# A change to a kernel

A Trainium2 kernel in raw Bass. Each change is traced through the code before it is run; then its result is given, and at the end why.

## The inputs

From the reference program:

~~~python
kernel_name = 'mk_adj_preln_d4_adj_64_9318b7'
~~~

The reference program's inputs, by name, type and shape:

~~~text
x: float32 [4096, 64]
adj: float32 [4096, 4096]
L0_gnn_t: float32 [1]
L1_gnn_W: float32 [2, 128, 64]
L2_gnn_weight: float32 [64, 64]
L2_gnn_bias: float32 [64]
L3_gnn_t: float32 [1]
L3_gnn_B: float32 [64, 64]
L3_gnn_W1: float32 [65, 256]
L3_gnn_b1: float32 [256]
L3_gnn_W2: float32 [256, 64]
L3_gnn_b2: float32 [64]
~~~

## The kernel

This version passes the check below. Parts that the changes do not touch are left out, as marked.

~~~python
from contextlib import ExitStack
import numpy as np
import concourse.bass as bass
from concourse import mybir
ALU = mybir.AluOpType
ACT = mybir.ActivationFunctionType
AX_X = mybir.AxisListType.X
F32 = mybir.dt.float32
F16 = mybir.dt.float16
BF16 = mybir.dt.bfloat16
U16 = mybir.dt.uint16
P = 128
N = 4096
D = 64
NT = N // P
W = 512
NC = N // W
TQ = 4
NQ = NT // TQ
BLK = TQ * W
EPS = 1e-5
PRO_GROUPS = 4
L0, L1A, L1B, L2, L3 = range(5)
SPLIT_SWEEPS = (L0, L1A, L1B, L3)
CACHED = (0, 4)
RINGED = (1, 2, 3, 5, 6, 7)
NR = len(RINGED)
SCALE = 4096.0
UNSCALE = 1.0 / (SCALE * SCALE)
NEIGH = 100
BIT = 128.0
L2_UNSCALE = 2.0 ** (127 - NEIGH) / SCALE
XW = 2 * D + 2
COLS = {}
_at = 0
for _name, _n in (("wagg0", D), ("wx0", D), ("wagg1", D), ("wx1", D), ("l2w", D), ("bT", D), ("w1", 256),
                  ("w2", 2 * D), ("w1t", 2), ("b1", 2), ("t", 1), ("bias", D), ("b2", D),
                  ("ident", P), ("joinA", D + 1), ("joinB", D + 1)):
    COLS[_name] = (_at, _at + _n)
    _at += _n
NCOLS = _at
LN_STEPS = 5
EPI_LINKS = {L0: 4 + LN_STEPS, L1A: 0, L1B: LN_STEPS, L2: LN_STEPS, L3: LN_STEPS + 5}
def loaded(p):
    if p == L0:
        return list(range(NQ))
    return list(reversed(RINGED)) if p == L2 else list(RINGED)
def slot_use(p, s, q):
    first = q < 4 if p != L2 else q >= 4
    return 2 * s + (0 if first else 1)
def split_no(p, c, q):
    if p == L0:
        return NQ * c + q
    before = {L1A: 0, L1B: 1, L3: 2}[p]
    return NQ * NC + NR * NC * before + NR * c + RINGED.index(q)
def ring_no(p, c, q):
    return NR * (NC * SPLIT_SWEEPS.index(p) + c) + RINGED.index(q)
def nat_no(p, c, i=0):
    return {L0: c, L1A: 8 + c, L1B: 16 + 2 * c + i, L2: 32 + 2 * c + i, L3: 48 + 2 * c + i}[p]
def tr_no(p, c, i=0):
    return {L1A: c, L1B: 8 + 2 * c + i, L2: 24 + c, L3: 32 + 3 * c + i}[p]
def row_no(p, c):
    return {L0: c, L1B: 8 + c, L2: 16 + c, L3: 24 + c}[p]
def ready_no(p, c):
    return {L0: 0, L2: NC}[p] + c
def h_no(p, c):
    return {L0: 0, L1B: NC, L2: 2 * NC, L3: 3 * NC}[p] + c
def x_no(p, c):
    return NC * p + c
def norm_no(p, c):
    return PRO_GROUPS + {L0: 0, L1B: NC, L2: 2 * NC, L3: 3 * NC}[p] + c
def link_base(p, c):
    return PROLOGUE_LINKS + sum(NC * EPI_LINKS[k] for k in range(p)) + EPI_LINKS[p] * c
PROLOGUE_LINKS = PRO_GROUPS * (LN_STEPS + 2)
HT_ACT = {L0: None, L1A: None, L1B: 6, L2: 6, L3: 5}
HT_PE = {L0: None, L1A: None, L1B: 5, L2: 5, L3: 4}
def sweep_steps(eng, step, finish):
    for p in range(5):
        step(p, 0, 0, (p - 1, NC - 1, 1) if p else None)
        start = 1
        if p == L0:
            step(p, 1, 1, (p, 0, 0))
            step(p, 2, 0, (p, 1, 1))
            start = 3
        with eng.Fori(start, NC - 1, 2) as c:
            step(p, c, 1, (p, c - 1, 0))
            step(p, c + 1, 0, (p, c, 1))
        step(p, NC - 1, 1, (p, NC - 2, 0))
    finish((L3, NC - 1, 1))
def gnn_kernel(nc, x_in, adj_in, wts_in, tri_in, out):
    x1_d = nc.dram_tensor("x1_rows", (P, NT * D), F32, kind="Internal").ap()
    x2_d = nc.dram_tensor("x2_rows", (P, NT * D), F32, kind="Internal").ap()
    x3_d = nc.dram_tensor("x3_rows", (P, NT * D), F32, kind="Internal").ap()
    rows_from = {L0: x_in, L1B: x1_d, L2: x2_d, L3: x3_d}
    rows_to = {L0: x1_d, L1B: x2_d, L2: x3_d, L3: out}
    with ExitStack() as ctx:
        def sb(name, shape, dt):
            return ctx.enter_context(nc.sbuf_tensor(name, shape, dt))
        def psum(name, shape, dt):
            return ctx.enter_context(nc.psum_tensor(name, shape, dt))
        def sem(name):
            return ctx.enter_context(nc.semaphore(name))
        cache = sb("cache", [P, NC * 2 * 2 * BLK], F16)
        ring = sb("ring", [P, 2, 2 * BLK], F16)
        land = sb("land", [P, 4, BLK], F32)
        X = [sb(f"X{i}", [P, NT * XW], F16) for i in range(2)]
        wts = sb("wts", [P, NCOLS], F32)
        ident16 = sb("ident16", [P, P], F16)
        ones16 = sb("ones16", [P, D + 2], F16)
        triA = sb("triA", [P, P], BF16)
        triB = sb("triB", [P, P], BF16)
        accS = sb("accS", [P, W], F32)
        accBS = sb("accBS", [P, W], F32)
        natS = sb("natS", [P, 4 * (D + 1)], F32)
        xin = sb("xin", [P, 4 * D], F32)
        zS = sb("zS", [P, 4 * D], F32)
        tS = sb("tS", [P, 4 * D], F32)
        hS = sb("hS", [P, 4 * D], F32)
        rowsum = sb("rowsum", [P, NT], F32)
        st = sb("st", [P, 16], F32)
        var = sb("var", [P, 8], F32)
        rstd = sb("rstd", [P, 8], F32)
        power = sb("power", [P, 8], F32)
        scale = sb("scale", [P, 1], F32)
        hbias = sb("hbias", [P, 2], F32)
        uS = ring[:, 0, :].bitcast(BF16)
        wS = ring[:, 1, :]
        hidS = land[:, 0, :]
        yS = land[:, 0, 2 * W:2 * W + 4 * D]
        x_all = cache[:, 15 * 2 * BLK:16 * 2 * BLK].bitcast(F32)
        pro = cache[:, 14 * 2 * BLK:15 * 2 * BLK].bitcast(F32)
        tri_f = cache[:, 13 * 2 * BLK:14 * 2 * BLK].bitcast(F32)
        accA = psum("accA", [P, 2, W], F32)
        spare = psum("spare", [P, 4, W], F32)
        nat = psum("nat", [P, W], F32)
        tr = psum("tr", [P, W], F32)
        landed = [sem(f"landed{i}") for i in range(4)]
        wts_in_s, tri_in_s, x_in_s = sem("wts_in"), sem("tri_in"), sem("x_in")
        hi_ready = sem("hi_ready")
        split_ready = sem("split_ready")
        ring_done = sem("ring_done")
        acc_evac, accb_evac = sem("acc_evac"), sem("accb_evac")
        nat_done, nat_evac, nat_used = sem("nat_done"), sem("nat_evac"), sem("nat_used")
        tr_done, tr_evac = sem("tr_done"), sem("tr_evac")
        h_ready = sem("h_ready")
        x_ready = sem("x_ready")
# ... lines 147 to 153 left out
        u_ready = sem("u_ready")
        tri_done = sem("tri_done")
        w_ready = sem("w_ready")
        w_used = sem("w_used")
        def wt(name, rows=P, lo=0, hi=None):
            a, b = COLS[name]
            return wts[0:rows, a + lo:(b if hi is None else a + hi)]
        def chunk_tiles(x, c, lo, n):
            v = x[:, bass.ds(c * (4 * XW), 4 * XW)].rearrange("p (t w) -> p t w", w=XW)
            return v[:, :, lo:lo + n]
        def tile(x, t, lo, n):
            return x[:, t * XW + lo:t * XW + lo + n]
        def cached(c, q, part, k=0, n=TQ):
            return cache[:, bass.ds(c * (4 * BLK) + ((q // 4) * 2 + part) * BLK + k * W, n * W)]
        def ringed(r, part, k=0, n=TQ):
            return ring[:, r % 2, part * BLK + k * W:part * BLK + (k + n) * W]
        def rows4(t):
            return t[:, 0:4 * D].rearrange("p (t d) -> p t d", d=D)
        def spread(col):
            return col.rearrange("p (t o) -> p t o", o=1).to_broadcast([P, col.shape[1], D])
        def over_tiles(name):
            return wt(name).rearrange("p (o d) -> p o d", o=1).to_broadcast([P, 4, D])
        block = ctx.enter_context(nc.Block())
        @block.sync
        def _(sp):
            sp.dma_start(x_all, x_in).then_inc(x_in_s, 16)
            sp.dma_start(wts[:, :], wts_in).then_inc(wts_in_s, 16)
            sp.dma_start(tri_f[:, 0:2 * P], tri_in).then_inc(tri_in_s, 16)
            def step(p, c, par, before):
                qs = loaded(p)
                for i, q in enumerate(qs):
                    if p == L0:
                        if i >= 4:
                            sp.wait_ge(split_ready, split_no(p, c, q - 4) + 1)
                        elif not (isinstance(c, int) and c == 0):
                            sp.wait_ge(split_ready, split_no(p, c - 1, q + 4) + 1)
                    else:
                        if i >= 3:
                            pp, pc, pq = p, c, qs[i - 3]
                        elif isinstance(c, int) and c == 0:
                            pp, pc = p - 1, NC - 1
                            pq = [b for b in loaded(pp) if b % 4 == q % 4][-1]
                        else:
                            pp, pc, pq = p, c - 1, qs[i + 3]
                        if pp == L2:
                            sp.wait_ge(u_ready, NT * pc + NT - TQ * pq)
                        else:
                            sp.wait_ge(split_ready, split_no(pp, pc, pq) + 1)
                    sp.dma_start(land[:, q % 4, :], adj_in[bass.ds(c * (NQ * P) + q * P, P), :])\
                        .then_inc(landed[q % 4], 16)
            sweep_steps(sp, step, lambda before: None)
        @block.gpsimd
        def _(pool):
            def inverse_root(number, ntile):
                pool.wait_ge(var_ready, number + 1)
                nc.gpsimd.tensor_tensor(rstd[:, 0:ntile], var[:, 0:ntile], power[:, 0:ntile], ALU.pow)\
                    .then_inc(rstd_ready, 1)
            def split_rows(p, c):
                nxt = X[(p + 1) % 2]
                hi, lo = chunk_tiles(nxt, c, 2, D), chunk_tiles(nxt, c, 2 + D, D)
                if p == L0:
                    pool.wait_ge(h_ready, h_no(p, c) + 1)
                    v = rows4(hS)
                elif p == L1A:
                    pool.wait_ge(x_ready, PRO_GROUPS + x_no(p, c))
                    pool.wait_ge(nat_evac, nat_no(p, c, 0) + 1)
                    nc.gpsimd.tensor_tensor(yS[:, :], natS[:, 0:4 * D], scale[:, 0:1].to_broadcast([P, 4 * D]), ALU.mult)\
                        .then_inc(nat_used, 1)
                    pool.wait_ge(nat_used, nat_no(p, c, 0) + 1)
                    v = rows4(yS)
                else:
                    pool.wait_ge(nat_evac, nat_no(p, c, 1) + 1)
                    v = rows4(natS)
                nc.gpsimd.tensor_copy(hi, v).then_inc(hi_rows, 1)
                pool.wait_ge(hi_rows, x_no(p, c) + 1)
                nc.gpsimd.tensor_tensor(lo, v, hi, ALU.subtract)\
                    .then_inc(x_ready if p in (L0, L1A) else nat_used, 1)
            def epilogue(e):
                p, c, par = e
                if p != L1A:
                    inverse_root(norm_no(p, c), 4)
                if p != L3:
                    split_rows(p, c)
            def step(p, c, par, before):
                if before:
                    epilogue(before)
            nc.gpsimd.memset(power[:, :], -0.5).then_inc(power_ready, 1)
            nc.gpsimd.memset(scale[:, :], SCALE).then_inc(power_ready, 1)
            pool.wait_ge(power_ready, 2)
            for g in range(PRO_GROUPS):
                inverse_root(g, 8)
            sweep_steps(pool, step, epilogue)
        @block.scalar
        def _(act):
            def xin_read(p, c):
                if p == L0:
                    act.wait_ge(rows_used, c + 1)
                else:
                    act.wait_ge(nat_used, nat_no(p, c, 0) + 1)
            def epilogue(at, e):
                p, c, par = e
                if at == 0 and p in rows_from:
                    if not (isinstance(c, int) and c == 0):
                        xin_read(p, c - 1)
                    elif p != L0:
                        xin_read({L1B: L0, L2: L1B, L3: L2}[p], NC - 1)
                    act.dma_start(xin[:, :], rows_from[p][:, bass.ds(c * (4 * D), 4 * D)]).then_inc(rows_in, 16)
                if at == 1:
                    if p == L2:
                        act.wait_ge(w_used, 16 * (c + 1))
                    else:
                        act.wait_ge(ring_done, ring_no(p, c, NQ - 1) + 1)
                    if not (isinstance(c, int) and c == 0 and p == L0):
                        act.wait_ge(nat_done, nat_no(p, c, 0))
                    nc.scalar.activation(accS[:, :], accA[:, par, :], ACT.Copy,
                                         scale=L2_UNSCALE if p == L2 else UNSCALE).then_inc(acc_evac, 1)
                    if p == L0:
                        nc.scalar.activation(accBS[0:D + 2, :], spare[0:D + 2, par, :], ACT.Copy, scale=UNSCALE)\
                            .then_inc(accb_evac, 1)
                    if p in (L1A, L1B):
                        act.wait_ge(tr_done, tr_no(p, c, 0) + 1)
                        nc.scalar.activation(accBS[:, :], tr[:, 0:W // 2].bitcast(F16), ACT.Copy, scale=1.0 / SCALE)\
                            .then_inc(tr_evac, 1)
                if at == 3:
                    n = nat_no(p, c, 0)
                    act.wait_ge(nat_done, n + 1)
                    if not (isinstance(n, int) and n == 0):
                        act.wait_ge(nat_used, n)
                    width = 4 * (D + 1) if p == L0 else 4 * D
                    nc.scalar.activation(natS[:, 0:width], nat[:, 0:width],
                                         ACT.Tanh if p in (L1A, L1B) else ACT.Copy).then_inc(nat_evac, 1)
                if at == HT_ACT[p]:
                    i = 1 if p == L1B else 0
                    act.wait_ge(tr_done, tr_no(p, c, i) + 1)
                    nc.scalar.activation(accBS[0:D, :], tr[0:D, :], ACT.Copy).then_inc(tr_evac, 1)
                if at == 7 and p in (L1B, L2):
                    n = nat_no(p, c, 1)
                    act.wait_ge(nat_done, n + 1)
                    act.wait_ge(nat_used, n)
                    nc.scalar.activation(natS[:, 0:4 * D], nat[:, 0:4 * D], ACT.Copy, scale=SCALE)\
                        .then_inc(nat_evac, 1)
                if p == L3 and at in (6, 7):
                    h = at - 6
                    act.wait_ge(tr_done, tr_no(p, c, 1 + h) + 1)
                    nc.scalar.activation(hidS[:, h * W:(h + 1) * W], tr[:, :], ACT.Tanh, bias=hbias[:, h:h + 1])\
                        .then_inc(tr_evac, 1)
                if p == L3 and at == 7:
                    n = nat_no(p, c, 1)
                    act.wait_ge(nat_done, n + 1)
                    act.wait_ge(nat_used, n)
                    nc.scalar.activation(natS[:, 0:4 * D], nat[:, 0:4 * D], ACT.Copy).then_inc(nat_evac, 1)
                if at == 7 and p in rows_to:
                    if p == L1B:
                        act.wait_ge(nat_used, nat_no(p, c, 0) + 1)
                    elif p == L3:
                        act.wait_ge(nat_used, nat_no(p, c, 1) + 1)
                    else:
                        act.wait_ge(rows_ready, ready_no(p, c) + 1)
                    act.dma_start(rows_to[p][:, bass.ds(c * (4 * D), 4 * D)], zS[:, :]).then_inc(rows_out, 16)
            def main(p, c, par, b):
                if p == L2:
                    for pair in (2 * b, 2 * b + 1):
                        act.wait_ge(tri_done, 16 * c + pair + 1)
                        if pair >= 4 or not (isinstance(c, int) and c == 0):
                            act.wait_ge(w_used, 16 * c + pair - 3)
                        k = pair % 2
                        nc.scalar.activation(wS[:, (pair % 4) * 2 * W:(pair % 4 + 1) * 2 * W].bitcast(U16),
                                             spare[:, 2 * k:2 * k + 2, :].rearrange("p a b -> p (a b)"), ACT.Relu)\
                            .then_inc(w_ready, 1)
                    return
                q = b
                if q not in loaded(p):
                    return
                s = NC * p + c
                act.wait_ge(landed[q % 4], (slot_use(p, s, q) + 1) * 16)
                if p == L0 and q in CACHED:
                    hi = cached(c, q, 0)
                else:
                    n = ring_no(p, c, q)
                    if not (isinstance(n, int) and n < 2):
                        act.wait_ge(ring_done, n - 1)
                    if p == L3 and isinstance(c, int) and c == 0 and q == RINGED[1]:
                        act.wait_ge(w_used, 16 * NC)
                    hi = ringed(RINGED.index(q), 0)
                nc.scalar.activation(hi, land[:, q % 4, :], ACT.Copy, scale=SCALE).then_inc(hi_ready, 1)
            def step(p, c, par, before):
                early = p == L2 and isinstance(c, int) and c == 0
                if early:
                    for b in range(NQ):
                        epilogue(b, before)
                for b in range(NQ):
                    main(p, c, par, b)
                    if before and not early:
                        epilogue(b, before)
            def finish(before):
                for b in range(NQ):
                    epilogue(b, before)
                act.wait_ge(rows_out, 16 * 4 * NC)
            act.wait_ge(const_ready, 1)
            sweep_steps(act, step, finish)
        @block.vector
        def _(dve):
            class Links:
                def __init__(self, base):
                    self.base, self.n = base, 0
                def wait(self):
                    dve.wait_ge(link, self.base + self.n)
                def __call__(self, ins):
                    ins.then_inc(link, 1)
                    self.n += 1
                    self.wait()
            def centre(L, z, t, s0, ntile):
                zv, tv, qv = (a.rearrange("p (t d) -> p t d", d=D) for a in (z, t, s0))
                L(nc.vector.tensor_reduce(st[:, 0:ntile], zv, AX_X, ALU.add))
                L(nc.vector.scalar_tensor_tensor(out=tv, in0=spread(st[:, 0:ntile]), scalar=-1.0 / D, in1=zv,
                                                 op0=ALU.mult, op1=ALU.add))
                L(nc.vector.tensor_tensor(qv, tv, tv, ALU.mult))
            def variance(L, s0, ntile):
                L(nc.vector.tensor_reduce(st[:, 8:8 + ntile], s0.rearrange("p (t d) -> p t d", d=D), AX_X, ALU.add))
                nc.vector.tensor_scalar(var[:, 0:ntile], st[:, 8:8 + ntile], D * EPS, None, ALU.add)\
                    .then_inc(var_ready, 1)
            def norm_relu(L, t, h, ntile, number, scale):
                tv = t.rearrange("p (t d) -> p t d", d=D)
                dve.wait_ge(rstd_ready, number + 1)
                L(nc.vector.tensor_tensor(tv, tv, spread(rstd[:, 0:ntile]), ALU.mult))
                return nc.vector.tensor_scalar(h, t, 0.0, scale * float(np.sqrt(D)), ALU.max, ALU.mult)
            links = {}
            def epilogue(at, e):
# ... lines 382 to 384 left out
                L = links[0]
# ... lines 386 to 389 left out
                def sums_in():
                    dve.wait_ge(nat_evac, n0 + 1)
                def rows_in_sbuf():
                    dve.wait_ge(rows_in, (k + 1) * 16)
                def rows_written():
                    if not (isinstance(k, int) and k == 0):
                        dve.wait_ge(rows_out, k * 16)
                if p == L0:
                    n5 = natS[:, 0:4 * (D + 1)].rearrange("p (t d) -> p t d", d=D + 1)
                    here = X[L0 % 2]
                    if at == 3:
                        sums_in()
                        if not (isinstance(c, int) and c == 0):
                            dve.wait_ge(x_ready, PRO_GROUPS + c)
                        L(nc.vector.tensor_tensor(rows4(hS), chunk_tiles(here, c, 2, D),
                                                  chunk_tiles(here, c, 2 + D, D), ALU.add))
# ... lines 406 to 418 left out
                    if at == 5:
                        dve.wait_ge(rows_ready, ready_no(p, c) + 1)
                        centre(L, zS[:, :], tS[:, :], hS[:, :], 4)
                    if at == 6:
                        variance(L, hS[:, :], 4)
                    if at == 7:
                        norm_relu(L, tS[:, :], hS[:, :], 4, norm_no(p, c), SCALE).then_inc(h_ready, 1)
                elif p in (L1B, L2):
                    if at == 3:
# ... lines 428 to 430 left out
                        new = zS if p == L1B else tS
                        nc.vector.tensor_tensor(new[:, :], xin[:, :], natS[:, 0:4 * D], ALU.add).then_inc(nat_used, 1)
                        dve.wait_ge(nat_used, n0 + 1)
                        if p == L2:
                            nc.vector.tensor_tensor(rows4(zS), rows4(tS), over_tiles("bias"), ALU.add)\
                                .then_inc(rows_ready, 1)
                            dve.wait_ge(rows_ready, ready_no(p, c) + 1)
                        centre(L, zS[:, :], tS[:, :], hS[:, :], 4)
                    if at == 4:
# ... lines 440 to 442 left out
                else:
                    if at == 1:
                        rows_in_sbuf()
                        dve.wait_ge(tr_evac, tr_no(p, c, 0))
                        centre(L, xin[:, :], tS[:, :], hS[:, :], 4)
                    if at == 2:
# ... lines 449 to 451 left out
                    if at == 4:
# ... lines 453 to 458 left out
                        sums_in()
                        nc.vector.tensor_tensor(tS[:, :], xin[:, :], natS[:, 0:4 * D], ALU.add).then_inc(nat_used, 1)
                        dve.wait_ge(nat_used, n0 + 1)
                        L(nc.vector.tensor_tensor(tS[:, :], tS[:, :], yS[:, :], ALU.add))
                        L(nc.vector.tensor_tensor(rows4(yS), rows4(tS), over_tiles("b2"), ALU.add))
                    if at == 7:
                        rows_written()
                        dve.wait_ge(nat_evac, nat_no(p, c, 1) + 1)
                        nc.vector.tensor_tensor(zS[:, :], yS[:, :], natS[:, 0:4 * D], ALU.add).then_inc(nat_used, 1)
            def main(p, c, par, b):
                if p == L2:
                    q = NQ - 1 - b
                    if q not in CACHED:
                        dve.wait_ge(landed[q % 4], (slot_use(p, NC * p + c, q) + 1) * 16)
                    for i in range(TQ):
                        k = TQ - 1 - i
                        t = TQ * b + i
                        src = cached(c, q, 0, k, 1) if q in CACHED else land[:, q % 4, k * W:(k + 1) * W]
                        u = uS[:, (t % 8) * W:(t % 8 + 1) * W]
                        if t >= 8 or not (isinstance(c, int) and c == 0):
                            dve.wait_ge(tri_done, 16 * c + (t - 7) // 2 + 1)
                        if t == 0:
                            nc.vector.tensor_scalar(u, src, 0.0, None, ALU.not_equal).then_inc(u_ready, 1)
                        else:
                            dve.wait_ge(u_ready, NT * c + t)
                            prev = uS[:, ((t - 1) % 8) * W:((t - 1) % 8 + 1) * W]
                            nc.vector.scalar_tensor_tensor(out=u, in0=src, scalar=0.0, in1=prev,
                                                           op0=ALU.not_equal, op1=ALU.add).then_inc(u_ready, 1)
                    return
                q = b
                if q not in loaded(p):
                    return
                n = split_no(p, c, q)
                dve.wait_ge(hi_ready, n + 1)
                if p == L0 and q in CACHED:
                    hi, lo = cached(c, q, 0), cached(c, q, 1)
                else:
                    hi, lo = ringed(RINGED.index(q), 0), ringed(RINGED.index(q), 1)
                nc.vector.scalar_tensor_tensor(out=lo, in0=land[:, q % 4, :], scalar=SCALE, in1=hi,
                                               op0=ALU.mult, op1=ALU.subtract).then_inc(split_ready, 1)
            def step(p, c, par, before):
                early = p == L2 and isinstance(c, int) and c == 0
                first = p == L0 and isinstance(c, int) and c == 0
                if early:
                    for b in range(NQ):
                        epilogue(b, before)
                for b in range(NQ):
                    if first and b % 2 == 0:
                        prologue_group(b // 2)
                    main(p, c, par, b)
                    if before and not early:
                        epilogue(b, before)
            def finish(before):
                for b in range(NQ):
                    epilogue(b, before)
            def prologue_group(g):
                L = Links(g * (LN_STEPS + 2))
                n = 8 * D
                z, t, s0 = x_all[:, g * n:(g + 1) * n], pro[:, 0:n], pro[:, n:2 * n]
                centre(L, z, t, s0, 8)
                variance(L, s0, 8)
                L(norm_relu(L, t, s0, 8, g, SCALE))
                v = X[0][:, g * 8 * XW:(g + 1) * 8 * XW].rearrange("p (t w) -> p t w", w=XW)
                sv = s0.rearrange("p (t d) -> p t d", d=D)
                L(nc.vector.tensor_copy(v[:, :, 2:2 + D], sv))
                nc.vector.tensor_tensor(v[:, :, 2 + D:2 + 2 * D], sv, v[:, :, 2:2 + D], ALU.subtract)\
                    .then_inc(x_ready, 1)
            dve.wait_ge(wts_in_s, 16)
            dve.wait_ge(tri_in_s, 16)
            dve.wait_ge(x_in_s, 16)
            nc.vector.tensor_copy(ident16[:, :], wt("ident"))
            nc.vector.tensor_copy(triA[:, :], tri_f[:, 0:P])
# ... lines 531 to 539 left out
        def _(pe):
            def nat_free(n):
                if not (isinstance(n, int) and n == 0):
                    pe.wait_ge(nat_evac, n)
            def tr_free(n):
                if not (isinstance(n, int) and n == 0):
                    pe.wait_ge(tr_evac, n)
            def acc_ordinal(p, c):
                return NC * p + c
            def epilogue(at, e):
                p, c, par = e
                if at == 0 and p in (L1A, L1B):
# ... lines 552 to 558 left out
                if at == 1:
                    n = nat_no(p, c, 0)
                    nat_free(n)
                    pe.wait_ge(acc_evac, acc_ordinal(p, c) + 1)
                    if p == L0:
                        pe.wait_ge(accb_evac, c + 1)
                        for j in range(4):
                            o = nat[:, j * (D + 1):(j + 1) * (D + 1)]
# ... lines 567 to 569 left out
                    elif p in (L1A, L1B):
                        pe.wait_ge(tr_evac, tr_no(p, c, 0) + 1)
                        k = 0 if p == L1A else 1
                        for j in range(4):
# ... lines 574 to 582 left out
                if at == HT_PE[p]:
                    n = tr_no(p, c, 1 if p == L1B else 0)
                    tr_free(n)
                    pe.wait_ge(h_ready, h_no(p, c) + 1)
                    for j in range(4):
                        last = nc.tensor.matmul(tr[0:D, j * P:(j + 1) * P], hS[:, j * D:(j + 1) * D], wt("ident"),
                                                start=True, stop=True)
                    last.then_inc(tr_done, 1)
                if at == 6 and p in (L1B, L2):
                    n = nat_no(p, c, 1)
                    nat_free(n)
                    pe.wait_ge(tr_evac, tr_no(p, c, 1 if p == L1B else 0) + 1)
                    w = wt("l2w" if p == L1B else "bT", D)
                    for j in range(4):
# ... lines 597 to 605 left out
                if at == 7 and p == L3:
                    n = nat_no(p, c, 1)
                    nat_free(n)
                    pe.wait_ge(tr_evac, tr_no(p, c, 2) + 1)
                    for j in range(4):
                        for h in range(2):
                            last = nc.tensor.matmul(nat[:, j * D:(j + 1) * D],
                                                    hidS[:, h * W + j * P:h * W + (j + 1) * P],
                                                    wt("w2", P, h * D, (h + 1) * D), start=(h == 0), stop=(h == 1))
                    last.then_inc(nat_done, 1)
            def main(p, c, par, b, before):
                x = X[p % 2]
                if p == L2:
                    for pair in (2 * b, 2 * b + 1):
                        triangle(c, pair)
                        if pair >= 2:
                            weigh(c, par, pair - 2)
                        elif before[0] == L2:
                            weigh(before[1], before[2], 14 + pair)
                    return
                q = b
                inring = q in RINGED
                if q in loaded(p):
                    pe.wait_ge(split_ready, split_no(p, c, q) + 1)
                if isinstance(c, int) and c == 0:
                    if p == L3:
                        pe.wait_ge(nat_used, nat_no(L2, q, 1) + 1)
                    else:
                        pe.wait_ge(x_ready, q // 2 + 1 if p == L0 else PRO_GROUPS + NC * (p - 1) + q + 1)
                for k in range(TQ):
                    t = TQ * q + k
                    first, end = t == 0, t == NT - 1
                    if inring:
                        hi, lo = (ringed(RINGED.index(q), part, k, 1) for part in range(2))
                    else:
                        hi, lo = (cached(c, q, part, k, 1) for part in range(2))
                    acc = accA[:, par, :]
                    both = tile(x, t, 2, 2 * D)
                    nc.tensor.matmul(acc, both, hi, start=first, stop=end and p == L0)
                    if p == L0:
                        accb = spare[0:D + 2, par, :]
                        nc.tensor.matmul(accb, tile(x, t, 0, D + 2), lo, start=first, stop=False)
                        last = nc.tensor.matmul(accb, ones16[:, :], hi, start=False, stop=end)
                    else:
                        last = nc.tensor.matmul(acc, both, lo, start=False, stop=end)
                if inring:
                    last.then_inc(ring_done, 1)
            def triangle(c, pair):
                pe.wait_ge(u_ready, NT * c + 2 * pair + 2)
                if pair >= 2 or not (isinstance(c, int) and c == 0):
                    pe.wait_ge(w_ready, 16 * c + pair - 1)
                for i in range(2):
                    t = 2 * pair + i
                    o = spare[:, 2 * (pair % 2) + i, :]
                    last = nc.tensor.matmul(o, triA[:, :], uS[:, (t % 8) * W:(t % 8 + 1) * W],
                                            start=True, stop=(t == 0))
                    if t:
                        last = nc.tensor.matmul(o, triB[:, :], uS[:, ((t - 1) % 8) * W:((t - 1) % 8 + 1) * W],
                                                start=False, stop=True)
                last.then_inc(tri_done, 1)
            def weigh(c, par, pair):
                pe.wait_ge(w_ready, 16 * c + pair + 1)
                for i in range(2):
                    t = 2 * pair + i
                    w = wS[:, ((pair % 4) * 2 + i) * W:((pair % 4) * 2 + i + 1) * W].bitcast(BF16)
                    last = nc.tensor.matmul(accA[:, par, :], tile(X[L2 % 2], NT - 1 - t, 2, 2 * D), w,
                                            start=(t == 0), stop=(t == NT - 1))
                last.then_inc(w_used, 1)
            def step(p, c, par, before):
                early = p == L2 and isinstance(c, int) and c == 0
                if early:
                    for b in range(NQ):
                        epilogue(b, before)
                    pe.wait_ge(nat_used, nat_no(L1B, NC - 1, 1) + 1)
                s = NC * p + c
                if not (isinstance(c, int) and c < 2 and p == L0):
                    pe.wait_ge(acc_evac, s - 1)
                    if p == L0:
                        pe.wait_ge(accb_evac, s - 1)
                if p == L3 and isinstance(c, int) and c == 0:
                    for pair in (14, 15):
                        weigh(before[1], before[2], pair)
                for b in range(NQ):
                    main(p, c, par, b, before)
                    if before and not early:
                        epilogue(b, before)
            def finish(before):
                for b in range(NQ):
                    epilogue(b, before)
            pe.wait_ge(const_ready, 1)
            sweep_steps(pe, step, finish)
def kernel(x, adj, L0_gnn_t, L1_gnn_W, L2_gnn_weight, L2_gnn_bias, L3_gnn_t, L3_gnn_B, L3_gnn_W1,
           L3_gnn_b1, L3_gnn_W2, L3_gnn_b2):
    import concourse.bacc as bacc
    from concourse.bass_utils import run_bass_kernel_spmd
    def host(a):
        return np.asarray(a)
    x_rows = np.ascontiguousarray(host(x).reshape(NT, P, D).transpose(1, 0, 2)).reshape(P, NT * D)
    blocks = np.ascontiguousarray(host(adj).reshape(NC, W, NQ, TQ, P).transpose(0, 2, 4, 3, 1))
    blocks = blocks.reshape(NC * NQ * P, BLK)
    wts = np.zeros((P, NCOLS), np.float32)
    def put(name, a):
        lo, hi = COLS[name]
        wts[0:a.shape[0], lo:hi] = a
    for k in range(2):
        for h in range(2):
            lo, hi = COLS[f"wagg{k}"]
            wts[h * D:(h + 1) * D, lo:hi] = host(L1_gnn_W)[k, 0:D]
            lo, hi = COLS[f"wx{k}"]
            wts[h * D:(h + 1) * D, lo:hi] = host(L1_gnn_W)[k, D:2 * D]
    put("l2w", host(L2_gnn_weight))
    put("bT", host(L3_gnn_B).T)
    put("w1", host(L3_gnn_W1)[0:D])
    put("w2", host(L3_gnn_W2).reshape(2, P, D).transpose(1, 0, 2).reshape(P, 2 * D))
    put("w1t", host(L3_gnn_W1)[D].reshape(2, P).T)
    put("b1", host(L3_gnn_b1).reshape(2, P).T)
    put("t", np.broadcast_to(host(L3_gnn_t).reshape(1, 1), (P, 1)))
    put("bias", np.broadcast_to(host(L2_gnn_bias).reshape(1, D), (P, D)))
    put("b2", np.broadcast_to(host(L3_gnn_b2).reshape(1, D), (P, D)))
    put("ident", np.eye(P, dtype=np.float32))
    eye = np.eye(D, dtype=np.float32)
    put("joinA", np.concatenate([np.concatenate([eye, eye], 0), np.zeros((P, 1), np.float32)], 1))
    join_b = np.zeros((P, D + 1), np.float32)
    join_b[2:2 + D, 0:D] = eye
    join_b[0, D] = 1.0
    put("joinB", join_b)
    i, j = np.arange(P)[:, None], np.arange(P)[None, :]
    tri_a = np.where(i > j, -BIT, np.where(i == j, NEIGH * BIT, 0.0)).astype(np.float32)
    tri_b = np.float32(-BIT) - tri_a
    tri = np.concatenate([tri_a, tri_b], 1)
    nc = bacc.Bacc("TRN2", target_bir_lowering=False, num_devices=1)
    arrays = {"x_rows": x_rows, "adj_blocks": blocks, "weights": wts, "triangles": tri}
    args = [nc.dram_tensor(n, a.shape, mybir.dt.from_np(a.dtype), kind="ExternalInput").ap()
            for n, a in arrays.items()]
    out = nc.dram_tensor("out_rows", (P, NT * D), F32, kind="ExternalOutput").ap()
    gnn_kernel(nc, *args, out)
    r = run_bass_kernel_spmd(nc, [arrays], core_ids=[0])
    got = r.results[0]["out_rows"]
    return np.ascontiguousarray(got.reshape(P, NT, D).transpose(1, 0, 2)).reshape(N, D)
~~~

## The check

Each version is built for the chip and then run in the instruction-level simulator with its race detector on. The run must end, and the outputs must be finite and agree with the reference within bounds. A version can fail by a data race, a semaphore race, a deadlock, NaN or inf, wrong values, a read of memory that it has not written, or a refusal by the build. The simulator fills memory that was never written with NaN and refuses most reads of bytes that still belong to an earlier tile. The race detector takes semaphore waits and drains, with what follows from them, as order. Queue order serves between TensorE's matmuls and transposes, except in the row-tile case below; on another engine it does not order a compute instruction's write after an earlier compute instruction's read, whatever the distance. It also counts as data races, when nothing orders them, two engines on one PSUM bank and 32-partition quadrant, reads included; two matmuls from different row tiles of one tiling mode into one bank and quadrant; and two Pool instructions in which different Q7 cores both read or both write the same 16 partitions, the cores being counted from each operand's start partition. A wait on an engine's compute instruction covers its earlier compute instructions. Most reads of SBUF or PSUM bytes last written under another tensor's name are refused, padding included.

## Change 1, to the kernel above

~~~diff
--- before.py
+++ after.py
@@ -15,16 +15,19 @@
 NT = N // P
 W = 512
 NC = N // W
-TQ = 4
+TQ = 2
 NQ = NT // TQ
 BLK = TQ * W
 EPS = 1e-5
 PRO_GROUPS = 4
 L0, L1A, L1B, L2, L3 = range(5)
 SPLIT_SWEEPS = (L0, L1A, L1B, L3)
-CACHED = (0, 4)
-RINGED = (1, 2, 3, 5, 6, 7)
+CACHED = tuple(range(0, NQ, 4))
+RINGED = tuple(q for q in range(NQ) if q % 4)
 NR = len(RINGED)
+LAND = 8
+LANDR = 6
+RING = 4
 SCALE = 4096.0
 UNSCALE = 1.0 / (SCALE * SCALE)
 NEIGH = 100
@@ -46,7 +49,7 @@
         return list(range(NQ))
     return list(reversed(RINGED)) if p == L2 else list(RINGED)
 def slot_use(p, s, q):
-    first = q < 4 if p != L2 else q >= 4
+    first = q < LAND if p != L2 else q >= LAND
     return 2 * s + (0 if first else 1)
 def split_no(p, c, q):
     if p == L0:
@@ -100,9 +103,9 @@
             return ctx.enter_context(nc.psum_tensor(name, shape, dt))
         def sem(name):
             return ctx.enter_context(nc.semaphore(name))
-        cache = sb("cache", [P, NC * 2 * 2 * BLK], F16)
-        ring = sb("ring", [P, 2, 2 * BLK], F16)
-        land = sb("land", [P, 4, BLK], F32)
+        cache = sb("cache", [P, NC * len(CACHED) * 2 * BLK], F16)
+        ring = sb("ring", [P, RING, 2 * BLK], F16)
+        land = sb("land", [P, LAND, BLK], F32)
         X = [sb(f"X{i}", [P, NT * XW], F16) for i in range(2)]
         wts = sb("wts", [P, NCOLS], F32)
         ident16 = sb("ident16", [P, P], F16)
@@ -123,18 +126,18 @@
         power = sb("power", [P, 8], F32)
         scale = sb("scale", [P, 1], F32)
         hbias = sb("hbias", [P, 2], F32)
-        uS = ring[:, 0, :].bitcast(BF16)
-        wS = ring[:, 1, :]
+        uS = ring[:, 0:2, :].rearrange("p a n -> p (a n)").bitcast(BF16)
+        wS = ring[:, 2:4, :].rearrange("p a n -> p (a n)")
         hidS = land[:, 0, :]
-        yS = land[:, 0, 2 * W:2 * W + 4 * D]
-        x_all = cache[:, 15 * 2 * BLK:16 * 2 * BLK].bitcast(F32)
-        pro = cache[:, 14 * 2 * BLK:15 * 2 * BLK].bitcast(F32)
-        tri_f = cache[:, 13 * 2 * BLK:14 * 2 * BLK].bitcast(F32)
+        yS = land[:, 4, 0:4 * D]
+        x_all = cache[:, 15 * NT * P:16 * NT * P].bitcast(F32)
+        pro = cache[:, 14 * NT * P:15 * NT * P].bitcast(F32)
+        tri_f = cache[:, 13 * NT * P:14 * NT * P].bitcast(F32)
         accA = psum("accA", [P, 2, W], F32)
         spare = psum("spare", [P, 4, W], F32)
         nat = psum("nat", [P, W], F32)
         tr = psum("tr", [P, W], F32)
-        landed = [sem(f"landed{i}") for i in range(4)]
+        landed = [sem(f"landed{i}") for i in range(LAND)]
         wts_in_s, tri_in_s, x_in_s = sem("wts_in"), sem("tri_in"), sem("x_in")
         hi_ready = sem("hi_ready")
         split_ready = sem("split_ready")
@@ -164,9 +167,9 @@
         def tile(x, t, lo, n):
             return x[:, t * XW + lo:t * XW + lo + n]
         def cached(c, q, part, k=0, n=TQ):
-            return cache[:, bass.ds(c * (4 * BLK) + ((q // 4) * 2 + part) * BLK + k * W, n * W)]
+            return cache[:, bass.ds(c * (len(CACHED) * 2 * BLK) + ((q // 4) * 2 + part) * BLK + k * W, n * W)]
         def ringed(r, part, k=0, n=TQ):
-            return ring[:, r % 2, part * BLK + k * W:part * BLK + (k + n) * W]
+            return ring[:, r % RING, part * BLK + k * W:part * BLK + (k + n) * W]
         def rows4(t):
             return t[:, 0:4 * D].rearrange("p (t d) -> p t d", d=D)
         def spread(col):
@@ -183,24 +186,24 @@
                 qs = loaded(p)
                 for i, q in enumerate(qs):
                     if p == L0:
-                        if i >= 4:
-                            sp.wait_ge(split_ready, split_no(p, c, q - 4) + 1)
+                        if i >= LAND:
+                            sp.wait_ge(split_ready, split_no(p, c, q - LAND) + 1)
                         elif not (isinstance(c, int) and c == 0):
-                            sp.wait_ge(split_ready, split_no(p, c - 1, q + 4) + 1)
+                            sp.wait_ge(split_ready, split_no(p, c - 1, q + LAND) + 1)
                     else:
-                        if i >= 3:
-                            pp, pc, pq = p, c, qs[i - 3]
+                        if i >= LANDR:
+                            pp, pc, pq = p, c, qs[i - LANDR]
                         elif isinstance(c, int) and c == 0:
                             pp, pc = p - 1, NC - 1
-                            pq = [b for b in loaded(pp) if b % 4 == q % 4][-1]
+                            pq = [b for b in loaded(pp) if b % LAND == q % LAND][-1]
                         else:
-                            pp, pc, pq = p, c - 1, qs[i + 3]
+                            pp, pc, pq = p, c - 1, qs[i + LANDR]
                         if pp == L2:
                             sp.wait_ge(u_ready, NT * pc + NT - TQ * pq)
                         else:
                             sp.wait_ge(split_ready, split_no(pp, pc, pq) + 1)
-                    sp.dma_start(land[:, q % 4, :], adj_in[bass.ds(c * (NQ * P) + q * P, P), :])\
-                        .then_inc(landed[q % 4], 16)
+                    sp.dma_start(land[:, q % LAND, :], adj_in[bass.ds(c * (NQ * P) + q * P, P), :])\
+                        .then_inc(landed[q % LAND], 16)
             sweep_steps(sp, step, lambda before: None)
         @block.gpsimd
         def _(pool):
@@ -312,42 +315,42 @@
                     act.dma_start(rows_to[p][:, bass.ds(c * (4 * D), 4 * D)], zS[:, :]).then_inc(rows_out, 16)
             def main(p, c, par, b):
                 if p == L2:
-                    for pair in (2 * b, 2 * b + 1):
-                        act.wait_ge(tri_done, 16 * c + pair + 1)
-                        if pair >= 4 or not (isinstance(c, int) and c == 0):
-                            act.wait_ge(w_used, 16 * c + pair - 3)
-                        k = pair % 2
-                        nc.scalar.activation(wS[:, (pair % 4) * 2 * W:(pair % 4 + 1) * 2 * W].bitcast(U16),
-                                             spare[:, 2 * k:2 * k + 2, :].rearrange("p a b -> p (a b)"), ACT.Relu)\
-                            .then_inc(w_ready, 1)
+                    pair = b
+                    act.wait_ge(tri_done, 16 * c + pair + 1)
+                    if pair >= 4 or not (isinstance(c, int) and c == 0):
+                        act.wait_ge(w_used, 16 * c + pair - 3)
+                    k = pair % 2
+                    nc.scalar.activation(wS[:, (pair % 4) * 2 * W:(pair % 4 + 1) * 2 * W].bitcast(U16),
+                                         spare[:, 2 * k:2 * k + 2, :].rearrange("p a b -> p (a b)"), ACT.Relu)\
+                        .then_inc(w_ready, 1)
                     return
                 q = b
                 if q not in loaded(p):
                     return
                 s = NC * p + c
-                act.wait_ge(landed[q % 4], (slot_use(p, s, q) + 1) * 16)
+                act.wait_ge(landed[q % LAND], (slot_use(p, s, q) + 1) * 16)
                 if p == L0 and q in CACHED:
                     hi = cached(c, q, 0)
                 else:
                     n = ring_no(p, c, q)
-                    if not (isinstance(n, int) and n < 2):
-                        act.wait_ge(ring_done, n - 1)
-                    if p == L3 and isinstance(c, int) and c == 0 and q == RINGED[1]:
+                    if not (isinstance(n, int) and n < RING):
+                        act.wait_ge(ring_done, n - RING + 1)
+                    if p == L3 and isinstance(c, int) and c == 0 and q == RINGED[2]:
                         act.wait_ge(w_used, 16 * NC)
                     hi = ringed(RINGED.index(q), 0)
-                nc.scalar.activation(hi, land[:, q % 4, :], ACT.Copy, scale=SCALE).then_inc(hi_ready, 1)
+                nc.scalar.activation(hi, land[:, q % LAND, :], ACT.Copy, scale=SCALE).then_inc(hi_ready, 1)
             def step(p, c, par, before):
                 early = p == L2 and isinstance(c, int) and c == 0
                 if early:
-                    for b in range(NQ):
-                        epilogue(b, before)
+                    for at in range(8):
+                        epilogue(at, before)
                 for b in range(NQ):
                     main(p, c, par, b)
-                    if before and not early:
-                        epilogue(b, before)
+                    if b % 2 and before and not early:
+                        epilogue(b // 2, before)
             def finish(before):
-                for b in range(NQ):
-                    epilogue(b, before)
+                for at in range(8):
+                    epilogue(at, before)
                 act.wait_ge(rows_out, 16 * 4 * NC)
             act.wait_ge(const_ready, 1)
             sweep_steps(act, step, finish)
@@ -469,7 +472,7 @@
                 if p == L2:
                     q = NQ - 1 - b
                     if q not in CACHED:
-                        dve.wait_ge(landed[q % 4], (slot_use(p, NC * p + c, q) + 1) * 16)
+                        dve.wait_ge(landed[q % LAND], (slot_use(p, NC * p + c, q) + 1) * 16)
                     for i in range(TQ):
                         k = TQ - 1 - i
                         t = TQ * b + i
@@ -494,23 +497,23 @@
                     hi, lo = cached(c, q, 0), cached(c, q, 1)
                 else:
                     hi, lo = ringed(RINGED.index(q), 0), ringed(RINGED.index(q), 1)
-                nc.vector.scalar_tensor_tensor(out=lo, in0=land[:, q % 4, :], scalar=SCALE, in1=hi,
+                nc.vector.scalar_tensor_tensor(out=lo, in0=land[:, q % LAND, :], scalar=SCALE, in1=hi,
                                                op0=ALU.mult, op1=ALU.subtract).then_inc(split_ready, 1)
             def step(p, c, par, before):
                 early = p == L2 and isinstance(c, int) and c == 0
                 first = p == L0 and isinstance(c, int) and c == 0
                 if early:
-                    for b in range(NQ):
-                        epilogue(b, before)
+                    for at in range(8):
+                        epilogue(at, before)
                 for b in range(NQ):
-                    if first and b % 2 == 0:
-                        prologue_group(b // 2)
+                    if first and b % 4 == 0:
+                        prologue_group(b // 4)
                     main(p, c, par, b)
-                    if before and not early:
-                        epilogue(b, before)
+                    if b % 2 and before and not early:
+                        epilogue(b // 2, before)
             def finish(before):
-                for b in range(NQ):
-                    epilogue(b, before)
+                for at in range(8):
+                    epilogue(at, before)
             def prologue_group(g):
                 L = Links(g * (LN_STEPS + 2))
                 n = 8 * D
@@ -616,22 +619,22 @@
             def main(p, c, par, b, before):
                 x = X[p % 2]
                 if p == L2:
-                    for pair in (2 * b, 2 * b + 1):
-                        triangle(c, pair)
-                        if pair >= 2:
-                            weigh(c, par, pair - 2)
-                        elif before[0] == L2:
-                            weigh(before[1], before[2], 14 + pair)
+                    pair = b
+                    triangle(c, pair)
+                    if pair >= 2:
+                        weigh(c, par, pair - 2)
+                    elif before[0] == L2:
+                        weigh(before[1], before[2], 14 + pair)
                     return
                 q = b
                 inring = q in RINGED
                 if q in loaded(p):
                     pe.wait_ge(split_ready, split_no(p, c, q) + 1)
-                if isinstance(c, int) and c == 0:
+                if isinstance(c, int) and c == 0 and q % 2 == 0:
                     if p == L3:
-                        pe.wait_ge(nat_used, nat_no(L2, q, 1) + 1)
+                        pe.wait_ge(nat_used, nat_no(L2, q // 2, 1) + 1)
                     else:
-                        pe.wait_ge(x_ready, q // 2 + 1 if p == L0 else PRO_GROUPS + NC * (p - 1) + q + 1)
+                        pe.wait_ge(x_ready, q // 4 + 1 if p == L0 else PRO_GROUPS + x_no(p - 1, q // 2) + 1)
                 for k in range(TQ):
                     t = TQ * q + k
                     first, end = t == 0, t == NT - 1
@@ -674,8 +677,8 @@
             def step(p, c, par, before):
                 early = p == L2 and isinstance(c, int) and c == 0
                 if early:
-                    for b in range(NQ):
-                        epilogue(b, before)
+                    for at in range(8):
+                        epilogue(at, before)
                     pe.wait_ge(nat_used, nat_no(L1B, NC - 1, 1) + 1)
                 s = NC * p + c
                 if not (isinstance(c, int) and c < 2 and p == L0):
@@ -687,11 +690,11 @@
                         weigh(before[1], before[2], pair)
                 for b in range(NQ):
                     main(p, c, par, b, before)
-                    if before and not early:
-                        epilogue(b, before)
+                    if b % 2 and before and not early:
+                        epilogue(b // 2, before)
             def finish(before):
-                for b in range(NQ):
-                    epilogue(b, before)
+                for at in range(8):
+                    epilogue(at, before)
             pe.wait_ge(const_ready, 1)
             sweep_steps(pe, step, finish)
 def kernel(x, adj, L0_gnn_t, L1_gnn_W, L2_gnn_weight, L2_gnn_bias, L3_gnn_t, L3_gnn_B, L3_gnn_W1,
~~~

### Trace

1. The diff, hunk by hunk.
- Constants: TQ=2, NQ=16, BLK=1024, CACHED=(0,4,8,12), RINGED has 12 members, NR=12, LAND=8, LANDR=6, RING=4.
- `slot_use`: the split point moves from 4 to 8.
- Shapes: `cache` [P,65536] F16, `ring` [P,4,2048] F16, `land` [P,8,1024] F32.
- Aliases: `uS` on ring slots 0-1, `wS` on slots 2-3, `yS` on land slot 4; `x_all`, `pro`, `tri_f` in units of NT*P; eight `landed` semaphores.
- `cached`, `ringed`: new strides.
- SP step: slot `q % LAND`; waits on `split_ready` and `u_ready` at distance 8 or 6.
- ACT main and step: one pair per b, `landed[q % LAND]`, `ring_done` distance, `w_used` wait at RINGED[2], epilogue `b // 2` on odd b.
- DVE L2 main: only the `landed` index.
- DVE split: `in0` slot, epilogue and prologue placement.
- PE main and step: one pair per b, `x_ready`/`nat_used` waits on even q, epilogue placement.

2. Space and aliases. `cache` was 8*4*2048=65536 and is 8*4*2*1024=65536. `ring` holds 8192 elements and `land` 8192 in both versions, so SBUF does not grow. NT*P=4096 equals the old 2*BLK, so the three prologue views keep their bytes. Chunk c of the cache still starts at c*8192 and its last block ends at (3*2+1)*1024+1024=8192. `uS` and `wS` are 4096 contiguous elements each, which is the 8*W that their indices reach. `hidS` is 1024 wide, exactly the 2*W it is written over. The host reshape gives 16*2*128=4096.

3. Can a DMA overwrite `hidS` (slot 0) or `yS` (slot 4)? RINGED mod 8 is {1,2,3,5,6,7}, so slots 0 and 4 receive DMAs only in L0 (q=0,8 and q=4,12). The first Pool write of `yS`, in the epilogue (L1A,0), follows `nat_evac`, which follows PE's matmuls of L1A chunk 0. Those waited for `split_ready` counts above all 128 L0 splits. That chain orders the write after DVE's last read of slot 4.

4. Landing counts. Each ringed slot takes two DMAs per step in every sweep (q and q+8). At L0, c=0, q=9, `slot_use` is 1 and ACT waits `landed[1]`>=32. At L2, c=0, s=24, q=15 comes first: use 48, wait 49*16=784 on `landed[7]`, and 24 steps of two DMAs precede it. The counts agree.

5. SP reuse waits. In L0, q=8 waits for the split of q=0; q=0 of chunk c waits for the split of q=8 of c-1. In L1A, i=6 is q=9 and `qs[0]`=1, both slot 1; i=0 with c>0 takes `qs[6]`=9. In L2, qs=[15,14,13,11,10,9,7,6,5,3,2,1]. Here i=6 is q=7, pq=15, and the wait is `u_ready`>=32c+32-30=32c+2, the two tiles t=0,1 of b=0. Each wait names the earlier user of the slot `q % LAND`, provided the readers use that slot.

6. Ring. NR=12 is a multiple of 4, so the slot `RINGED.index(q) % 4` equals n mod 4. `act.wait_ge(ring_done, n - RING + 1)` at n=4 asks for 1, the matmuls of use 0; at n=383 it asks for 380. At L3, c=0, indices 0 and 1 overwrite `uS`. ACT's last L2 main waited `tri_done`>=16*7+16=128, which covers all triangles. Index 2 overwrites `wS` behind `act.wait_ge(w_used, 16 * NC)`, and index 3 is issued after that wait. DVE's `lo` writes follow `hi_ready`. The ring is ordered.

7. Does the new epilogue placement close a cycle at c=0?
- L0: PE at q=4 waits `x_ready`>=2, and DVE runs `prologue_group(1)` before main b=4. A group has 8 tiles, which is four q.
- L1A: PE at q=14 waits `x_ready`>=4+7+1=12. This needs Pool's split of (L0,7), hence `h_ready` from DVE's at=7 after main b=15. That main needs ACT's hi of q=15 (index 11), which waits for ring index 7, q=10. PE has issued q=10 before q=14.
- L3: PE at q=14 waits `nat_used`>=nat_no(L2,7,1)+1=48. This needs ACT's at=7 after main 15, and `nat_done` from PE's at=6, issued after q=13. PE's at=6 needs `tr_evac` from ACT's at=6 after main 13, which waits for ring index 5 (q=7).
No wait points forward in PE's stream. Parts of the DVE and PE epilogues are left out, and their waits are not judged here.

8. L2 pairs. b=0..15 gives pairs 0..15 as before; `tri_done`, `w_ready` and `w_used` count 16 per chunk. DVE's t=2b+i runs 0..31, and for t=8 the wait is `tri_done`>=16c+1 by the unchanged formula. The removed loops carried no wait that is lost.

9. The DVE read in L2. The wait was changed to `dve.wait_ge(landed[q % LAND], ...)`. The source line is outside the diff and still reads `src = cached(c, q, 0, k, 1) if q in CACHED else land[:, q % 4, k * W:(k + 1) * W]`. SP writes block q to `land[:, q % LAND, :]`. Do the slots agree?
- q=15: written to slot 7, read from slot 3.
- q=14: written to 6, read from 2.
- q=13: written to 5, read from 1.
- q=11, 10, 9: 3, 2, 1 on both sides.
- q=7, 6, 5: written to 7, 6, 5, read from 3, 2, 1.
- q=3, 2, 1: agree.
Half of the loaded blocks are read from the wrong slot. The bytes are in range and were written under the name `land`, so the read is neither refused nor NaN.

10. Is the misplaced read ordered against the DMAs? Take L2, c=0. SP issues q=15 after `split_ready`>=128+96+84+11+1=320, then q=14 and q=13, then q=11 into slot 3 after `split_ready`>=128+96+84+8+1=317, which is already met. No `u_ready` wait precedes that DMA; the first is at i=6. So the write of slot 3 does not wait for DVE's t=0.
In the other direction, DVE at b=0 waits only `landed[7]`>=784 and then reads `land[:, 3, 512:1024]`. Its earlier waits in the early epilogue lead back to L1B work, whose last wait on `landed[3]` is for 768, the DMA of L1B. The Trainium skill, "DMA: Bandwidth & Descriptors", states that a DMA's data has landed once its full completion count has arrived. The DMA of q=11 is issued later than that of q=15, so `landed[7]` says nothing of it. The DMA write and the DVE read of slot 3 have no order either way.

11. The same holds for b=1 (slot 2 against the DMA of q=10) and b=2 (slot 1 against q=9). At b=8, q=7 reads slot 3 while the DMA of q=3 waits only for `u_ready`>=32c+32-22=32c+10, which DVE passes at b=4. The neighbour counts in `uS` are also formed from the wrong adjacency blocks, so wrong values would follow at the output.

12. Weighing. Space, counts, ring and the printed waits of L0, L1A and L1B close, so the run should reach L2. The first instruction of DVE's L2 main reads slot 3 of `land` with nothing ordering it against the DMA of block 11, on every schedule. The race detector should report that before any output is compared; wrong values rank second. The forecast is a data race on `land`.

Verdict before the run: it fails with a data race (chance of passing: 2 in 100).

### Result

The version failed with a data race.

~~~text
RaceCondition: Single-core race (core 0)
READ(land) without proper synchronization with prior op WRITE(land) that updates landed3 to 784, but this READ only waited on landed3 >= 768. The prior op is SDMA packets on HWDGE queue of SP (qSPDynamicHW) engines 0,1,2,3,4,5,6,7,8,9,10,11,12,13,14,15 (#326 on engine 0).
Prior Instruction I-1137 :  SP DMACopy wait:S[split_ready]>=317 out=[dt.float32@land_set+3072:[[8192, 128], [1, 1024]]] in=[dt.float32@adj_blocks_set+1441792:[[1024, 128], [1, 1024]]] queue=qSPDynamicHW mode=Copy oob_is_err=True cce_op=AluOpType.bypass single_packet=False ant_dge_precooked=True  update:S[landed3]+=16
Current Instruction I-5045 : DVE TensorScalarPtr wait:S[landed7]>=784 out=[dt.bfloat16@ring_set:[[8192, 128], [1, 512]]] in=[dt.float32@land_set+3584:[[8192, 128], [1, 512]], 0] op0=AluOpType.not_equal reverse0=False op1=AluOpType.bypass reverse1=False apply_transpose=False is_tensor_scalar_addr=False is_scalar_tensor_tensor=False is_tensor_tensor_scan=False negate_second_output=False  update:S[u_ready]++1
~~~

## Trying a fix

Step 9 names this fault and step 10 its missing order: I-1137 writes block 11 to slot 3 (offset 3072) and raises landed3 to 784; I-5045 waits only on landed7 for block 15, yet reads offset 3584, slot 3, through the unchanged `q % 4`.

~~~diff
--- before.py
+++ after.py
@@ -477,5 +477,5 @@
                         k = TQ - 1 - i
                         t = TQ * b + i
-                        src = cached(c, q, 0, k, 1) if q in CACHED else land[:, q % 4, k * W:(k + 1) * W]
+                        src = cached(c, q, 0, k, 1) if q in CACHED else land[:, q % LAND, k * W:(k + 1) * W]
                         u = uS[:, (t % 8) * W:(t % 8 + 1) * W]
                         if t >= 8 or not (isinstance(c, int) and c == 0):
~~~

The read now uses the slot that SP writes and whose landed semaphore DVE awaits; the `u_ready` reuse counts then name its last reader too. No count or space total changes. Blocks 15 to 1 map to slots 7, 6, 5, 3, 2, 1 twice. L2 and L3 have not yet run cleanly, so a hidden fault in the epilogue's left-out lines remains possible, but the printed ring, weighing and L3 handover waits close. Chance of passing: 91 in 100.

The patched version passed the check.

The pass confirms that this one index closed the fault and that no second one hid behind it in the simulator; the patched version was not run on a chip. The patch cures the fault: DVE reads the block that SP loaded for it, so the values are mended with the order. It adds no wait and gives up no part of the change. The forecast's doubt about left-out epilogue lines is settled for this check.

## Why change 1 failed

The rule that decides the case: a DMA's data has landed once its full completion count has arrived (the Trainium skill, "DMA: Bandwidth & Descriptors"), and the count of a DMA issued before it says nothing of it. Before the change, the DMA, the semaphore and the read all used `q % 4`, so DVE's wait covered the slot it read.

A chip would be harmed too (not run): by the code, blocks 15, 14, 13, 7, 6 and 5 are read from slots meant for other blocks, whatever the timing.

The trace in hindsight. Step 9 found the stale `q % 4`, and step 10 decided the case by naming the pair of accesses that the message reports.

Step 7 rested in part on left-out epilogue lines and said so. Step 3's chain through `nat_evac`, and step 10's bound from the early epilogue, also pass through partly left-out lines; the message confirms that bound. The pass of the patched version settles, in the simulator, the doubts on deadlock, ring order and the moved `yS`. The wrong values of step 11 come from the same line and were never compared in the failing run, which stopped at the race; the patched version's outputs agree with the reference within bounds.

To carry over. When a change alters the number of slots in a DMA landing buffer, search for every remaining use of the old modulus, including lines outside the diff. For each reader, check that the slot read, the semaphore waited on and the slot the DMA writes use the same index.
